# A change to a kernel

A Trainium2 kernel in raw Bass. Each change is traced through the code before it is run; then its result is given, and at the end why.

## The inputs

The reference program's inputs, by name, type and shape:

~~~text
L0_attn_x: float32 [2, 1024, 512]
L0_attn_wq: float32 [512, 512]
L0_attn_bq: float32 [512]
L0_attn_wk: float32 [512, 512]
L0_attn_bk: float32 [512]
L0_attn_wv: float32 [512, 512]
L0_attn_bv: float32 [512]
L0_attn_wo: float32 [512, 512]
L0_attn_bo: float32 [512]
L0_ffn_W_router: float32 [512, 8]
L0_ffn_W_gate: float32 [512, 1376]
L0_ffn_W_up: float32 [512, 1376]
L0_ffn_W_down: float32 [1376, 512]
L0_ffn_sA_gate: float32 [512, 8]
L0_ffn_sB_gate: float32 [8, 1376]
L0_ffn_sA_up: float32 [512, 8]
L0_ffn_sB_up: float32 [8, 1376]
L0_ffn_sA_down: float32 [1376, 8]
L0_ffn_sB_down: float32 [8, 512]
L0_ffn_A_gate: float32 [8, 512, 8]
L0_ffn_B_gate: float32 [8, 8, 1376]
L0_ffn_A_up: float32 [8, 512, 8]
L0_ffn_B_up: float32 [8, 8, 1376]
L0_ffn_A_down: float32 [8, 1376, 8]
L0_ffn_B_down: float32 [8, 8, 512]
L0_ffn_expert_bias: float32 [8]
~~~

## The kernel

This version passes the check below. Parts that the changes do not touch are left out, as marked.

~~~python
import math
from contextlib import ExitStack
import concourse.bass as bass
from concourse import mybir
ALU = mybir.AluOpType
ACT = mybir.ActivationFunctionType
AXX = mybir.AxisListType.X
F32 = mybir.dt.float32
F32R = mybir.dt.float32r
P = 128
BATCH, SEQ, D = 2, 1024, 512
TOK = BATCH * SEQ
KD = D // P
TILES = TOK // P
TB = SEQ // P
GT = 4
GN = GT * P
GROUPS = TOK // GN
GB = GROUPS // BATCH
HEADS, DK = 16, 32
E, R = 8, 8
TOP_K = 2
ER = E * R
DFF = 1376
FC = -(-DFF // P)
NZ = 2 * ER + 2 * R + E
AUG = P + 1
UPW = 2 * KD * P
UPB = 2 * 2 * P
UPC = UPW + UPB
DNC = D + ER + R
SH = ER
SL = ER + R
SH2 = 96
EPS_LN, EPS = 1e-5, 1e-8
RSCALE = 1.0 / R
ROUTE_STEPS = 10
INPUTS = {
# ... lines 39 to 43 left out
def program(nc, dram, out, scr_hi, scr_lo, scr_z, scr_att):
    ctx = ExitStack()
    with ctx:
        def sem(name):
            return ctx.enter_context(nc.semaphore(name))
        def sb(name, shape, dt=F32):
            return ctx.enter_context(nc.sbuf_tensor(name, shape, dt))
        ident = sb("ident_sb", [P, P])
        wtok = sb("wtok", [P, TILES, E])
        bdn = sb("bdn", [P, 2, D], F32R)
        up_raw = sb("up_raw", [P, FC, UPC])
        dn_raw = sb("dn_raw", [P, FC, DNC])
        kvacc = sb("kvacc", [P, BATCH, KD, AUG])
        bo_b = sb("bo_b", [P, D])
        bv_b = sb("bv_b", [P, D])
        bq_c = sb("bq_c", [P, KD])
        nbq = sb("nbq", [P, KD])
        base = -(-nc.sbuf_base // 32) * 32
        place = [base]
        def at(name, shape, dt=F32):
            size = 4 * math.prod(shape[1:])
            t = nc.alloc_sbuf_tensor_at(name, shape, dt, offset=place[0])
            place[0] += -(-size // 32) * 32
            assert place[0] <= nc.sbuf_usable_end, (name, place[0])
            return t
        x3_h = at("x3_h", [P, KD, GN], F32R)
        x3_l = at("x3_l", [P, KD, GN], F32R)
        m_h = at("m_h", [P, BATCH, KD, D], F32R)
        wq_at = place[0]
        wq_h = at("wq_h", [P, KD, D], F32R)
        wq_l = at("wq_l", [P, KD, D], F32R)
        qrelu = at("qrelu", [P, GN])
        qexp = at("qexp", [P, 2, GN])
        den = qexp[:, 0, :]
        m_l_at = place[0]
        m_l = at("m_l", [P, BATCH, KD, D], F32R)
        ksel = at("ksel", [P, BATCH, KD, HEADS])
        hrow = at("hrow", [P, KD, P], F32R)
        qf_at = place[0]
# ... lines 83 to 85 left out
        end_at = place[0]
        kcur = at("kcur", [P, KD, HEADS])
        rr = at("rr", [P, GN], F32R)
        x3r = at("x3r", [P, 2, D])
        place[0] = qf_at
        kvm = at("kvm", [P, KD, P])
        kvt_h = at("kvt_h", [P, KD, P], F32R)
        kvt_l = at("kvt_l", [P, KD, P], F32R)
        wo_h = at("wo_h", [P, KD, D], F32R)
        wo_l = at("wo_l", [P, KD, D], F32R)
        assert place[0] <= end_at - 4 * 4 * P
        place[0] = m_l_at
        w_raw = at("w_raw", [P, 2, KD, D])
        raw_end = place[0]
        place[0] = end_at
        hmask = at("hmask", [P, P])
        hcol = at("hcol", [P, KD, HEADS])
        hrow_raw = at("hrow_raw", [P, KD, P])
        bdn_raw = at("bdn_raw", [P, 2, D])
        place[0] = base
        wk_h = at("wk_h", [P, KD, D], F32R)
        wk_l = at("wk_l", [P, KD, D], F32R)
        wv_h = at("wv_h", [P, KD, D], F32R)
# ... lines 109 to 115 left out
        xn = at("xn", [P, D])
        assert place[0] <= m_l_at
        place[0] = raw_end
        xin = at("xin", [P, 2, D])
        kb = at("kb", [P, D])
        krelu = at("krelu", [P, D])
        kexp = at("kexp", [P, D])
        kf = at("kf", [P, 2, D])
        vf = at("vf", [P, 2, KD, AUG])
        stats = at("stats", [P, 6])
# ... lines 126 to 143 left out
        zf = at("zf", [P, 2, ER])
        zs = at("zs", [P, 2, R])
        zst = at("zst", [P, 2, 2, P], F32R)
        assert place[0] <= end_at - 4 * 4 * P
        place[0] = end_at - 4 * 4 * P
        zt = at("zt", [P, 2 * 2, P], F32R)
        assert place[0] <= end_at, (place[0], end_at)
        place[0] = base
# ... lines 152 to 169 left out
        bank = [ctx.enter_context(nc.psum_tensor(f"bank{i}", [P, 512], F32)) for i in range(2)]
        pair = ctx.enter_context(nc.psum_tensor("bank23", [P, 2, 512], F32))
        bank += [pair[:, 0, :], pair[:, 1, :]]
        bank += [ctx.enter_context(nc.psum_tensor(f"bank{i}", [P, 512], F32)) for i in range(4, 8)]
        ps_xt, ps_k, ps_kv, ps_v, ps_z, ps_zt = bank[0], bank[1], pair, bank[4], bank[5], bank[6]
        ps_q, ps_den, ps_exp, ps_att = [bank[0], bank[1]], bank[2], [bank[4], bank[5]], [bank[6], bank[7]]
        ps_out, ps_zd, ps_g, ps_u, ps_t = bank[0:4], bank[4], bank[5], bank[6], bank[7]
        consts_in = sem("consts_in")
# ... lines 178 to 195 left out
        k_ready = sem("k_ready")
        kb_done = sem("kb_done")
# ... lines 198 to 200 left out
        vf_done = sem("vf_done")
        z_ready = sem("z_ready")
# ... lines 203 to 207 left out
        kv_ready = sem("kv_ready")
        kvacc_done = sem("kvacc_done")
        zt_ready = sem("zt_ready")
        zt_done = sem("zt_done")
        scr_x = [sem("scr_x_even"), sem("scr_x_odd")]
# ... lines 213 to 220 left out
        act1 = sem("act1")
        pool1 = sem("pool1")
        s2_in = sem("s2_in")
        up_in = sem("up_in")
        dn_in = sem("dn_in")
        kvm_done = sem("kvm_done")
        kvt_ready = sem("kvt_ready")
        kvt_h_done = sem("kvt_h_done")
        kvt_l_done = sem("kvt_l_done")
        m_ready = sem("m_ready")
        m_h_done = sem("m_h_done")
        m_l_done = sem("m_l_done")
        w2_h = sem("w2_h")
        w2_l = sem("w2_l")
        x3_in = sem("x3_in")
# ... lines 236 to 238 left out
        qexp_done = sem("qexp_done")
        q_done = sem("q_done")
# ... lines 241 to 247 left out
        qnh_done = sem("qnh_done")
        qnl_done = sem("qnl_done")
        att_ready = sem("att_ready")
        x3r_in = [sem("x3r_even"), sem("x3r_odd")]
        xbo_done = sem("xbo_done")
        att_done = sem("att_done")
        att_out = sem("att_out")
# ... lines 255 to 277 left out
        kvb_done = sem("kvb_done")
        bdn_done = sem("bdn_done")
        out_done = sem("out_done")
        def wait(eng, s, value):
            if not isinstance(value, int) or value > 0:
                eng.wait_ge(s, value)
        def tiles(eng, body):
            body(0, 0, 0)
            with eng.Fori(0, TILES // 2 - 2) as p:
                body(2 * p + 1, p, 1)
                body(2 * p + 2, p + 1, 0)
            for t in range(TILES - 3, TILES):
                body(t, t // 2, t % 2)
        def ahead(t, n):
            return not isinstance(t, int) or t + n < TILES
        block = ctx.enter_context(nc.Block())
        @block.sync
        def _(sp):
            def load_x(t, s):
                sp.dma_start(xin[:, s, :], dram["x"][bass.ds(t * P, P), :]).then_inc(xin_done[s], 16)
            load_x(0, 0)
            load_x(1, 1)
            sp.dma_start(ident[:], dram["ident"]).then_inc(ident_in, 16)
            sp.dma_start(w_raw[:, 0], dram["wkT"]).then_inc(wk_in, 16)
            sp.dma_start(w_raw[:, 1], dram["wvT"]).then_inc(wv_in, 16)
            sp.dma_start(a_raw[:], dram["a_all"]).then_inc(a_in, 16)
            sp.wait_ge(ln_done, 1)
            load_x(2, 0)
            def x3_load(g):
                sp.dma_start(x3_h[:].bitcast(F32), scr_hi[:, :, bass.ds(g * GN, GN)]).then_inc(x3_in, 16)
                sp.dma_start(x3_l[:].bitcast(F32), scr_lo[:, :, bass.ds(g * GN, GN)]).then_inc(x3_in, 16)
            def store_z(t):
                sp.wait_ge(zt_done, t + 1)
                sp.dma_start(scr_z[:, :, bass.ds(t * P, P)], zt[:].bitcast(F32)).then_inc(scr_zd, 16)
            def stage1(t, s, more=True):
                if more:
                    sp.wait_ge(ln_done, t + 2)
                    load_x(t + 3, 1 - s)
                sp.wait_ge(xtl, t + 1)
                sp.dma_start(scr_hi[:, :, bass.ds(t * P, P)], xt_h[:, s].bitcast(F32)).then_inc(scr_x[s], 16)
                sp.dma_start(scr_lo[:, :, bass.ds(t * P, P)], xt_l[:, s].bitcast(F32)).then_inc(scr_x[s], 16)
# ... lines 319 to 321 left out
            sp.wait_ge(wset_l, 2)
            sp.dma_start(w_raw[:, 0], dram["woT"]).then_inc(s2_in, 16)
            sp.dma_start(w_raw[:, 1], dram["wqT"]).then_inc(s2_in, 16)
            def load_ffn(c):
                sp.dma_start(up_raw[:, bass.ds(c, 1)], dram["ffn_up"][:, bass.ds(c, 1)]).then_inc(up_in, 16)
                sp.dma_start(dn_raw[:, bass.ds(c, 1)], dram["ffn_dn"][:, bass.ds(c, 1)]).then_inc(dn_in, 16)
            with sp.Fori(0, TILES // 2 - 2) as p:
                stage1(2 * p + 1, 1)
# ... lines 330 to 335 left out
            stage1(TILES - 2, 0, more=False)
            store_z(TILES - 3)
            stage1(TILES - 1, 1, more=False)
            sp.wait_ge(z_ready, TILES)
            for s in range(2):
                sp.wait_ge(scr_x[s], 32 * TILES // 2)
            x3_load(0)
            store_z(TILES - 2)
            store_z(TILES - 1)
            def x4_load(g):
                for i, src in enumerate((scr_hi, scr_lo)):
                    sp.dma_start(x4[:, bass.ds(g % 2, 1), i].rearrange("p o k n -> p (o k) n").bitcast(F32),
                                 src[:, :, bass.ds(g * GN, GN)]).then_inc(x4_in, 16)
            def x3r_load(t, s):
                sp.dma_start(x3r[:, s, :], dram["x"][bass.ds(t * P, P), :]).then_inc(x3r_in[s], 16)
            def att_store(g, more):
                for j in range(GT):
                    t = g * GT + j
                    sp.wait_ge(att_done, t + 1)
                    sp.dma_start(scr_att[bass.ds(t * P, P), :], x3r[:, j % 2, :]).then_inc(att_out, 16)
                    sp.wait_ge(att_out, 16 * (t + 1))
                    if more or j + 2 < GT:
                        x3r_load(t + 2, j % 2)
            sp.wait_ge(bdn_done, 1)
            sp.wait_ge(m_l_done, BATCH * KD)
            x3r_load(0, 0)
            x3r_load(1, 1)
            sp.wait_ge(q_ready, KD)
            x3_load(1)
            early = TILES // 2 - 2
            for c in range(early, FC - GROUPS + 2):
                load_ffn(c)
            with sp.Fori(0, GROUPS - 2) as g:
                sp.wait_ge(q_ready, KD * (g + 2))
# ... lines 370 to 376 left out
            def z4_load(g):
                sp.dma_start(z4[:].bitcast(F32), scr_z[:, :, bass.ds(g * GN, GN)]).then_inc(z4_in, 16)
            def res_load(g):
                sp.dma_start(res[:], scr_att[bass.ds(g * GN, GN), :].rearrange("(j p) n -> p j n", p=P)).then_inc(res_in, 16)
            def store(g):
                for j in range(GT):
# ... lines 383 to 398 left out
        def _(pool):
# ... lines 400 to 422 left out
            def route(t):
# ... lines 424 to 439 left out
                tt(wtok[:, bass.ds(t, 1), :].rearrange("p o e -> p (o e)"), sel[:], ssum[:, 0:1].to_broadcast([P, E]),
                   ALU.mult).then_inc(route_done, 1)
            rstd_of(0)
            rstd_of(1)
# ... lines 444 to 448 left out
            def key_sums(g):
                wait(pool, den_ready, g)
                nc.gpsimd.tensor_copy(kcur[:], ksel[:, bass.ds(g // GB, 1)].rearrange("p o k n -> p (o k) n")
                                      ).then_inc(kcur_done, 1)
            def residual(g):
                for j in range(GT):
                    pool.wait_ge(x3r_in[j % 2], 16 * (2 * g + j // 2 + 1))
                    nc.gpsimd.tensor_tensor(x3r[:, j % 2, :], x3r[:, j % 2, :], bo_b[:], ALU.add).then_inc(xbo_done, 1)
            pool.wait_ge(bdn_done, 1)
            pool.wait_ge(m_l_done, BATCH * KD)
            key_sums(0)
            with pool.Fori(1, GROUPS) as g:
                key_sums(g)
                residual(g - 1)
            residual(GROUPS - 1)
        @block.scalar
        def _(act):
            def round_to(dst, src):
                return nc.scalar.activation(dst, src, ACT.Copy)
            def shared_cols(st):
                return st[:, :, 1, SH:].rearrange("p a (b c) -> p a b c", c=32)[:, :, :, 0:R]
            def tokens_hi(t, s, uses):
                act.wait_ge(xt_ready, t + 1)
                wait(act, scr_x[s], 32 * uses)
                round_to(xt_h[:, s].rearrange("p k n -> p (k n)"), ps_xt[:]).then_inc(xth, 1)
            def lora_hi(t):
                act.wait_ge(zf_done, t + 1)
                round_to(zst[:, :, :, 0:ER], zf[:].unsqueeze(2).to_broadcast([P, 2, 2, ER]))
                round_to(shared_cols(zst), zs[:].unsqueeze(2).to_broadcast([P, 2, 2, R])).then_inc(zhi_done, 1)
            def lora_out(t):
                act.wait_ge(zt_ready, t + 1)
                act.wait_ge(scr_zd, 16 * (t + 1))
                round_to(zt[:].rearrange("p k n -> p (k n)"), ps_zt[:]).then_inc(zt_done, 1)
            def stage1(t, half, s):
                act.wait_ge(kb_done, t + 1)
                nc.scalar.activation(krelu[:], kb[:], ACT.Relu, scale=-1.0).then_inc(act1, 1)
                act.wait_ge(act1, t + 1)
                wait(act, kf_done, t)
                nc.scalar.activation(kexp[:], krelu[:], ACT.Exp, scale=-1.0).then_inc(kexp_done, 1)
                if ahead(t, 1):
                    tokens_hi(t + 1, 1 - s, half + s)
                act.wait_ge(v_ready, t + 1)
                round_to(vf[:, s, :, 0:P], ps_v[:].rearrange("p (k n) -> p k n", n=P)).then_inc(vf_done, 1)
                if not (isinstance(t, int) and t == 0):
                    lora_hi(t - 1)
                act.wait_ge(zraw_done, t + 1)
                nc.scalar.activation(rexp[:], zraw[:, NZ - E:], ACT.Exp, scale=-1.0).then_inc(rexp_done, 1)
                if not (isinstance(t, int) and t == 0):
                    lora_out(t - 1)
            act.sem_inc(scr_zd, 16)
            tokens_hi(0, 0, 0)
            act.wait_ge(wk_in, 16)
            round_to(wk_h[:], w_raw[:, 0]).then_inc(wset_h, 1)
            act.wait_ge(wv_in, 16)
            round_to(wv_h[:], w_raw[:, 1]).then_inc(wset_h, 1)
            act.wait_ge(a_in, 16)
            round_to(a_h[:], a_raw[:]).then_inc(wset_h, 1)
            act.wait_ge(cleared, 1)
            tiles(act, stage1)
            lora_hi(TILES - 1)
            lora_out(TILES - 1)
            act.wait_ge(s2_in, 96)
            act.wait_ge(kv_ready, TILES)
            act.wait_ge(kvm_done, 1)
            round_to(wo_h[:], w_raw[:, 0]).then_inc(w2_h, 1)
            for b in range(BATCH):
                act.wait_ge(kvt_ready, b + 1)
                wait(act, m_ready, b * KD)
                round_to(kvt_h[:].rearrange("p k n -> p (k n)"), ps_zt[:]).then_inc(kvt_h_done, 1)
                if b == 0:
                    round_to(wq_h[:], w_raw[:, 1]).then_inc(w2_h, 1)
                for c in range(KD):
                    act.wait_ge(m_ready, b * KD + c + 1)
                    round_to(m_h[:, b, c], [ps_k, ps_v][c % 2][:]).then_inc(m_h_done, 1)
            round_to(hrow[:], hrow_raw[:]).then_inc(w2_h, 1)
            round_to(bdn[:], bdn_raw[:]).then_inc(w2_h, 1)
            def queries(g):
                for c in range(KD):
                    n = g * KD + c
                    act.wait_ge(q_ready, n + 1)
                    wait(act, qexp_done, n)
                    nc.scalar.activation(qrelu[:], ps_q[c % 2][:], ACT.Relu, scale=-1.0,
                                         bias=nbq[:, c:c + 1]).then_inc(qrelu_done, 1)
                    act.wait_ge(qrelu_done, n + 1)
                    wait(act, q_done, n - 1)
                    nc.scalar.activation(qexp[:, c % 2, :], qrelu[:], ACT.Exp, scale=-1.0).then_inc(qexp_done, 1)
            def normalised(g):
                act.wait_ge(rden_done, g + 1)
                round_to(rr[0:HEADS, :], den[0:HEADS, :]).then_inc(rr_h, 1)
                wait(act, att_ready, g * GT)
                for c in range(KD):
                    act.wait_ge(qn_done, g * KD + c + 1)
                    round_to(qn_h[:, c, :], qf[:, c, :]).then_inc(qnh_done, 1)
            act.wait_ge(m_l_done, BATCH * KD)
            act.wait_ge(rr_clear, 1)
            queries(0)
            normalised(0)
# ... lines 546 to 548 left out
            def split_up(c, s, through):
                act.wait_ge(u_ready, through + 1)
                round_to(up_h[:, s, :], up_raw[:, bass.ds(c, 1), :].rearrange("p o n -> p (o n)")).then_inc(uph_done, 1)
            def split_dn(c, s, through):
                act.wait_ge(d_done, through + 1)
                round_to(dn_h[:, s, :], dn_raw[:, bass.ds(c, 1), :].rearrange("p o n -> p (o n)")).then_inc(dnh_done, 1)
            def chunk(n, c, s, first=False, last=False, before=None):
                if not last:
                    split_up(c + 1, 1 - s, n)
# ... lines 558 to 604 left out
        def _(dve):
            def sub(dst, a, b):
                return nc.vector.tensor_tensor(dst, a, b.bitcast(F32), ALU.subtract)
            def clear():
                nc.vector.memset(kvacc[:], 0.0).then_inc(kvacc_done, 1)
                nc.vector.memset(zst[:].bitcast(F32), 0.0)
                nc.vector.memset(vf[:, :, :, P:AUG], 1.0).then_inc(cleared, 1)
                dve.wait_ge(cleared, 1)
# ... lines 613 to 628 left out
            def key_values(t, pair):
                dve.wait_ge(kv_ready, t + 1)
                acc = kvacc[:, bass.ds(pair // (TB // 2), 1)].rearrange("p o (a b) n -> p (o a) (b n)", b=2)
                nc.vector.tensor_tensor(acc, acc, ps_kv[:, :, 0:2 * AUG], ALU.add).then_inc(kvacc_done, 1)
                dve.wait_ge(kvacc_done, pair + 2)
# ... lines 634 to 636 left out
            def compare(t):
                dve.wait_ge(rden1_done, t + 1)
                nc.vector.reciprocal(score[:], rden1[:]).then_inc(score_done, 1)
                dve.wait_ge(score_done, 2 * t + 1)
                nc.vector.tensor_tensor(biased[:], score[:], eb_b[:], ALU.add).then_inc(score_done, 1)
                dve.wait_ge(score_done, 2 * t + 2)
                other = biased[:].unsqueeze(1).to_broadcast([P, E, E])
                own = biased[:].unsqueeze(2).to_broadcast([P, E, E])
                nc.vector.tensor_tensor(gt[:], other, own, ALU.is_gt)
                nc.vector.tensor_tensor(eq[:], other, own, ALU.is_equal).then_inc(ahead_done, 1)
            def select(t):
                dve.wait_ge(rank_done, t + 1)
                nc.vector.scalar_tensor_tensor(sel[:], rank[:], float(TOP_K), score[:], ALU.is_lt, ALU.mult
                                               ).then_inc(sel_done, 1)
            def lora_weighted(t):
                dve.wait_ge(route_done, t + 1)
                nc.vector.tensor_scalar(zs[:], zraw[:, 2 * ER:2 * ER + 2 * R].rearrange("p (a r) -> p a r", a=2),
                                        RSCALE, None, ALU.mult)
                weight = wtok[:, bass.ds(t, 1), :].unsqueeze(3).to_broadcast([P, 1, E, R])
                for a in range(2):
                    last = nc.vector.tensor_tensor(
                        zf[:, a:a + 1].rearrange("p a (e r) -> p a e r", e=E),
                        zraw[:, a * ER:(a + 1) * ER].rearrange("p (a e r) -> p a e r", a=1, e=E), weight, ALU.mult)
                last.then_inc(zf_done, 1)
            def lora_lo(t):
                dve.wait_ge(zf_done, t + 1)
                dve.wait_ge(zhi_done, t + 1)
                stack_lo(zst, zf, zs).then_inc(zst_done, 1)
            def stage1(t, half, s):
                first = isinstance(t, int) and t == 0
                if not first:
                    compare(t - 1)
                    select(t - 1)
                dve.wait_ge(k_ready, t + 1)
                nc.vector.tensor_tensor(kb[:], ps_k[:], bk_b[:], ALU.add).then_inc(kb_done, 1)
                if ahead(t, 2):
                    stats_of(t + 2, s, half + 1)
                dve.wait_ge(kexp_done, t + 1)
                nc.vector.scalar_tensor_tensor(kf[:, s, :], kb[:], 0.0, kexp[:], ALU.max, ALU.add).then_inc(kf_done, 1)
                if ahead(t, 1):
                    tokens_lo(t + 1, 1 - s)
                if not first:
                    lora_weighted(t - 1)
                if ahead(t, 2):
                    normalise(t + 2, s)
                if not first:
                    lora_lo(t - 1)
                dve.wait_ge(z_ready, t + 1)
                nc.vector.tensor_copy(zraw[:], ps_z[:, 0:NZ]).then_inc(zraw_done, 1)
                if s == 0 and not first:
                    key_values(t - 1, half - 1)
# ... lines 688 to 692 left out
            dve.wait_ge(wset_h, 1)
            sub(wk_l[:], w_raw[:, 0], wk_h[:]).then_inc(wset_l, 1)
            dve.wait_ge(wset_h, 2)
            sub(wv_l[:], w_raw[:, 1], wv_h[:]).then_inc(wset_l, 1)
            dve.wait_ge(wset_h, 3)
            sub(a_l[:], a_raw[:], a_h[:]).then_inc(wset_l, 1)
            clear()
            dve.wait_ge(consts_in, 96)
            tiles(dve, stage1)
            compare(TILES - 1)
            select(TILES - 1)
            lora_weighted(TILES - 1)
            lora_lo(TILES - 1)
            key_values(TILES - 1, TILES // 2 - 1)
            dve.wait_ge(s2_in, 96)
            nc.vector.tensor_scalar(nbq[:], bq_c[:], -1.0, None, ALU.mult)
            for b in range(BATCH):
                wait(dve, kvt_ready, b)
                for c in range(KD):
                    nc.vector.scalar_tensor_tensor(kvm[:, c, :], bv_b[:, c * P:(c + 1) * P], kvacc[:, b, c, P:AUG],
                                                   kvacc[:, b, c, 0:P], ALU.mult, ALU.add).then_inc(kvb_done, 1)
                dve.wait_ge(kvb_done, (b + 1) * KD)
                nc.vector.tensor_tensor(kvm[:], kvm[:], hmask[:].unsqueeze(1).to_broadcast([P, KD, P]),
                                        ALU.mult).then_inc(kvm_done, 1)
                nc.vector.tensor_tensor(ksel[:, b], hcol[:], kvacc[:, b, :, P:AUG].to_broadcast([P, KD, HEADS]), ALU.mult)
                if b == 0:
                    dve.wait_ge(w2_h, 1)
                    dve.wait_ge(zt_done, TILES)
                    sub(wo_l[:], w_raw[:, 0], wo_h[:]).then_inc(w2_l, 1)
                dve.wait_ge(kvt_h_done, b + 1)
                sub(kvt_l[:].rearrange("p k n -> p (k n)"), ps_zt[:], kvt_h[:].rearrange("p k n -> p (k n)")
                    ).then_inc(kvt_l_done, 1)
                for c in range(KD):
                    dve.wait_ge(m_h_done, b * KD + c + 1)
                    if b == 0 and c == 0:
                        dve.wait_ge(w2_h, 2)
                        sub(wq_l[:], w_raw[:, 1], wq_h[:]).then_inc(w2_l, 1)
                        dve.wait_ge(w2_l, 2)
                    sub(m_l[:, b, c], [ps_k, ps_v][c % 2][:], m_h[:, b, c]).then_inc(m_l_done, 1)
            dve.wait_ge(w2_h, 4)
            for r0, r1 in ((0, ER), (SH2, P)):
                last = sub(bdn[r0:r1, 1], bdn_raw[r0:r1, 1], bdn[r0:r1, 1])
            last.then_inc(bdn_done, 1)
            def queries(g):
                for c in range(KD):
                    n = g * KD + c
                    dve.wait_ge(qrelu_done, n + 1)
                    nc.vector.tensor_scalar(qf[:, c, :], ps_q[c % 2][:], bq_c[:, c:c + 1], 0.0, ALU.add, ALU.max
                                            ).then_inc(qmax_done, 1)
                    dve.wait_ge(qmax_done, n + 1)
                    dve.wait_ge(qexp_done, n + 1)
                    nc.vector.tensor_tensor(qf[:, c, :], qf[:, c, :], qexp[:, c % 2, :], ALU.add).then_inc(q_done, 1)
            def attention(g, js):
                for j in js:
                    t = g * GT + j
                    dve.wait_ge(att_ready, t + 1)
                    dve.wait_ge(xbo_done, t + 1)
                    nc.vector.tensor_tensor(x3r[:, j % 2, :], x3r[:, j % 2, :], ps_att[j % 2][:], ALU.add
                                            ).then_inc(att_done, 1)
            def group(g, first=False):
                queries(g)
                if not first:
                    attention(g - 1, (0, 1))
                dve.wait_ge(den_ready, g + 1)
                nc.vector.tensor_scalar(den[0:HEADS, :], ps_den[0:HEADS, :], EPS, None, ALU.add).then_inc(dene_done, 1)
                dve.wait_ge(dene_done, g + 1)
                nc.vector.reciprocal(den[0:HEADS, :], den[0:HEADS, :]).then_inc(rden_done, 1)
                dve.wait_ge(rden_done, g + 1)
                dve.wait_ge(rr_h, g + 1)
                sub(rr[DK:DK + HEADS, :], den[0:HEADS, :], rr[0:HEADS, :]).then_inc(rr_done, 1)
                if not first:
                    attention(g - 1, (2, 3))
# ... lines 765 to 849 left out
        def _(pe):
            def product(dst, lhs, rhs, start, stop, **kw):
                (lh, ll), (rh, rl) = lhs, rhs
                nc.tensor.matmul(dst, lh, rh, start=start, stop=False, **kw)
                nc.tensor.matmul(dst, lh, rl, start=False, stop=False, **kw)
                return nc.tensor.matmul(dst, ll, rh, start=False, stop=stop, **kw)
            def tile_of(dst, s, wh, wl):
                for k in range(KD):
                    last = product(dst, (xt_h[:, s, k, :], xt_l[:, s, k, :]), (wh[:, k, :], wl[:, k, :]),
                                   k == 0, k == KD - 1)
                return last
            def transpose_tokens(t):
                pe.wait_ge(ln_done, t + 1)
                wait(pe, xtl, t)
                for k in range(KD):
                    last = nc.tensor.transpose(ps_xt[:, k * P:(k + 1) * P], xn[:, k * P:(k + 1) * P], ident[:])
                last.then_inc(xt_ready, 1)
            def finish(t, pair, s):
                pe.wait_ge(kf_done, t + 1)
                pe.wait_ge(vf_done, t + 1)
                if s == 0:
                    pe.wait_ge(kvacc_done, pair + 1)
                for c in range(KD):
                    last = nc.tensor.matmul(ps_kv[:, c // 2, (c % 2) * AUG:(c % 2 + 1) * AUG],
                                            kf[:, s, c * P:(c + 1) * P], vf[:, s, c, :],
                                            start=(s == 0 and c % 2 == 0), stop=(s == 1), skip_group_check=True)
                last.then_inc(kv_ready, 1)
                pe.wait_ge(zst_done, t + 1)
                for k in range(4):
                    last = nc.tensor.transpose(ps_zt[:, k * P:(k + 1) * P], zst[:, k // 2, k % 2, :].bitcast(F32), ident[:])
                last.then_inc(zt_ready, 1)
            def stage1(t, half, s):
                first = isinstance(t, int) and t == 0
                pe.wait_ge(xtl, t + 1)
                wait(pe, kb_done, t)
                if first:
                    pe.wait_ge(wset_l, 1)
                tile_of(ps_k[:], s, wk_h, wk_l).then_inc(k_ready, 1)
                if ahead(t, 1):
                    transpose_tokens(t + 1)
                wait(pe, vf_done, t)
                if first:
                    pe.wait_ge(wset_l, 2)
                tile_of(ps_v[:], s, wv_h, wv_l).then_inc(v_ready, 1)
                wait(pe, zraw_done, t)
                if first:
                    pe.wait_ge(wset_l, 3)
                tile_of(ps_z[:, 0:NZ], s, a_h, a_l).then_inc(z_ready, 1)
                if not first:
                    finish(t - 1, half - 1 + s, 1 - s)
            pe.sem_inc(u_ready, 1)
            pe.sem_inc(d_done, 1)
            pe.wait_ge(ident_in, 16)
            transpose_tokens(0)
            tiles(pe, stage1)
            finish(TILES - 1, TILES // 2 - 1, 1)
            for b in range(BATCH):
                pe.wait_ge(kvm_done, b + 1)
                wait(pe, kvt_l_done, b)
                if b == 0:
                    pe.wait_ge(zt_done, TILES)
                for c in range(KD):
                    last = nc.tensor.transpose(ps_zt[:, c * P:(c + 1) * P], kvm[:, c, :], ident[:])
                last.then_inc(kvt_ready, 1)
                pe.wait_ge(kvt_l_done, b + 1)
                pe.wait_ge(w2_l, 1)
                for c in range(KD):
                    wait(pe, m_l_done, b * KD + c - 1)
                    product([ps_k, ps_v][c % 2][:], (kvt_h[:, c, :], kvt_l[:, c, :]), (wo_h[:, c, :], wo_l[:, c, :]),
                            True, True).then_inc(m_ready, 1)
            def queries(g):
                pe.wait_ge(x3_in, 32 * (g + 1))
                for c in range(KD):
                    wait(pe, qmax_done, g * KD + c - 1)
                    for k in range(KD):
                        cols = slice(c * P, (c + 1) * P)
                        last = product(ps_q[c % 2][:], (wq_h[:, k, cols], wq_l[:, k, cols]), (x3_h[:, k, :], x3_l[:, k, :]),
                                       k == 0, k == KD - 1)
                    last.then_inc(q_ready, 1)
            def denominators(g):
                pe.wait_ge(kcur_done, g + 1)
                pe.wait_ge(q_done, (g + 1) * KD)
                wait(pe, rden_done, g)
                for c in range(KD):
                    last = nc.tensor.matmul(ps_den[0:HEADS, :], kcur[:, c, :], qf[:, c, :], start=(c == 0), stop=(c == KD - 1))
                last.then_inc(den_ready, 1)
            def expand(g):
                pe.wait_ge(rr_done, g + 1)
                for c in range(KD):
                    wait(pe, qn_done, g * KD + c - 1)
                    nc.tensor.matmul(ps_exp[c % 2][:], hrow[:, c, :], rr[:], start=True, stop=True).then_inc(exp_ready, 1)
            def attention(g, js):
                pe.wait_ge(qnl_done, (g + 1) * KD)
                for j in js:
                    t = g * GT + j
                    if j >= 2:
                        pe.wait_ge(att_done, t - 1)
                    for c in range(KD):
                        rhs = [m[:, bass.ds(g // GB, 1), c, :].rearrange("p o n -> p (o n)") for m in (m_h, m_l)]
                        cols = slice(j * P, (j + 1) * P)
                        last = product(ps_att[j % 2][:], (qn_h[:, c, cols], qn_l[:, c, cols]), rhs, c == 0, c == KD - 1)
                    last.then_inc(att_ready, 1)
            pe.wait_ge(w2_l, 2)
            pe.wait_ge(m_l_done, BATCH * KD)
            queries(0)
            denominators(0)
            pe.wait_ge(w2_h, 3)
            expand(0)
            with pe.Fori(1, GROUPS) as g:
                queries(g)
                attention(g - 1, (0, 1))
                denominators(g)
                attention(g - 1, (2, 3))
                expand(g)
            attention(GROUPS - 1, range(GT))
            def gate_or_up(g, n, s, a, first=False):
                dst, free, ready = ((ps_g, silu_done, g_ready), (ps_u, h_done, u_ready))[a]
                pe.wait_ge(upl_done, n + 1)
# ... lines 968 to 981 left out
            def gate_up(g, n, s):
                gate_or_up(g, n, s, 0)
                gate_or_up(g, n, s, 1)
# ... lines 985 to 1046 left out
def kernel(**inputs):
# ... lines 1048 to 1053 left out
    def chunked(w):
        return np.ascontiguousarray(w.reshape(-1, P, w.shape[1]).transpose(1, 0, 2))
# ... lines 1056 to 1059 left out
    def experts_in(a):
        return a.transpose(1, 0, 2).reshape(a.shape[1], ER)
    def experts_out(b):
        return b.reshape(ER, b.shape[2])
# ... lines 1064 to 1100 left out
    for name, shape in INPUTS.items():
        feeds[f"in_{name}"] = np.ascontiguousarray(arrays[name])
        assert feeds[f"in_{name}"].shape == shape
        dram[name] = nc.dram_tensor(f"in_{name}", shape, F32, kind="ExternalInput").ap()
    out = nc.dram_tensor("out_0", (TOK, D), F32, kind="ExternalOutput").ap()
    scr_hi = nc.dram_tensor("scr_hi", (P, KD, TOK), F32, kind="Internal").ap()
    scr_lo = nc.dram_tensor("scr_lo", (P, KD, TOK), F32, kind="Internal").ap()
    scr_z = nc.dram_tensor("scr_z", (P, 4, TOK), F32, kind="Internal").ap()
    scr_att = nc.dram_tensor("scr_att", (TOK, D), F32, kind="Internal").ap()
# ... lines 1110 to 1113 left out
~~~

## The check

Each version is built for the chip and then run in the instruction-level simulator with its race detector on. The run must end, and the outputs must be finite and agree with the reference within bounds. A version can fail by a data race, a semaphore race, a deadlock, NaN or inf, wrong values, a read of memory that it has not written, or a refusal by the build. The simulator fills memory that was never written with NaN and refuses most reads of bytes that still belong to an earlier tile. The race detector takes semaphore waits and drains, with what follows from them, as order. Queue order serves between TensorE's matmuls and transposes, except in the row-tile case below; on another engine it does not order a compute instruction's write after an earlier compute instruction's read, whatever the distance. It also counts as data races, when nothing orders them, two engines on one PSUM bank and 32-partition quadrant, reads included; two matmuls from different row tiles of one tiling mode into one bank and quadrant; and two Pool instructions in which different Q7 cores both read or both write the same 16 partitions, the cores being counted from each operand's start partition. A wait on an engine's compute instruction covers its earlier compute instructions. Most reads of SBUF or PSUM bytes last written under another tensor's name are refused, padding included.

## Change 1, to the kernel above

~~~diff
--- before.py
+++ after.py
@@ -51,28 +51,33 @@
         ident = sb("ident_sb", [P, P])
         wtok = sb("wtok", [P, TILES, E])
         bdn = sb("bdn", [P, 2, D], F32R)
-        up_raw = sb("up_raw", [P, FC, UPC])
         dn_raw = sb("dn_raw", [P, FC, DNC])
         kvacc = sb("kvacc", [P, BATCH, KD, AUG])
         bo_b = sb("bo_b", [P, D])
-        bv_b = sb("bv_b", [P, D])
         bq_c = sb("bq_c", [P, KD])
         nbq = sb("nbq", [P, KD])
-        base = -(-nc.sbuf_base // 32) * 32
-        place = [base]
+        place = [-(-nc.sbuf_base // 32) * 32]
         def at(name, shape, dt=F32):
             size = 4 * math.prod(shape[1:])
             t = nc.alloc_sbuf_tensor_at(name, shape, dt, offset=place[0])
             place[0] += -(-size // 32) * 32
             assert place[0] <= nc.sbuf_usable_end, (name, place[0])
             return t
+        up_at = place[0]
+        up_raw = at("up_raw", [P, FC, UPC])
+        base = place[0]
+        LATE = -(-2 * KD * D // UPC)
+        place[0] = up_at + 4 * (FC - LATE) * UPC
+        wo_h = at("wo_h", [P, KD, D], F32R)
+        wo_l = at("wo_l", [P, KD, D], F32R)
+        assert place[0] <= base
+        place[0] = base
         x3_h = at("x3_h", [P, KD, GN], F32R)
         x3_l = at("x3_l", [P, KD, GN], F32R)
         m_h = at("m_h", [P, BATCH, KD, D], F32R)
         wq_at = place[0]
         wq_h = at("wq_h", [P, KD, D], F32R)
         wq_l = at("wq_l", [P, KD, D], F32R)
-        qrelu = at("qrelu", [P, GN])
         qexp = at("qexp", [P, 2, GN])
         den = qexp[:, 0, :]
         m_l_at = place[0]
@@ -86,14 +91,11 @@
         end_at = place[0]
         kcur = at("kcur", [P, KD, HEADS])
         rr = at("rr", [P, GN], F32R)
-        x3r = at("x3r", [P, 2, D])
+        x3r = at("x3r", [P, GT, D])
         place[0] = qf_at
-        kvm = at("kvm", [P, KD, P])
+        kvm = at("kvm", [P, BATCH, KD, P])
         kvt_h = at("kvt_h", [P, KD, P], F32R)
         kvt_l = at("kvt_l", [P, KD, P], F32R)
-        wo_h = at("wo_h", [P, KD, D], F32R)
-        wo_l = at("wo_l", [P, KD, D], F32R)
-        assert place[0] <= end_at - 4 * 4 * P
         place[0] = m_l_at
         w_raw = at("w_raw", [P, 2, KD, D])
         raw_end = place[0]
@@ -102,6 +104,7 @@
         hcol = at("hcol", [P, KD, HEADS])
         hrow_raw = at("hrow_raw", [P, KD, P])
         bdn_raw = at("bdn_raw", [P, 2, D])
+        bv_b = at("bv_b", [P, D])
         place[0] = base
         wk_h = at("wk_h", [P, KD, D], F32R)
         wk_l = at("wk_l", [P, KD, D], F32R)
@@ -116,10 +119,12 @@
         xn = at("xn", [P, D])
         assert place[0] <= m_l_at
         place[0] = raw_end
+        kexp = at("kexp", [P, D])
+        assert place[0] <= qf_at
+        place[0] = qf_at
         xin = at("xin", [P, 2, D])
         kb = at("kb", [P, D])
         krelu = at("krelu", [P, D])
-        kexp = at("kexp", [P, D])
         kf = at("kf", [P, 2, D])
         vf = at("vf", [P, 2, KD, AUG])
         stats = at("stats", [P, 6])
@@ -144,8 +149,6 @@
         zf = at("zf", [P, 2, ER])
         zs = at("zs", [P, 2, R])
         zst = at("zst", [P, 2, 2, P], F32R)
-        assert place[0] <= end_at - 4 * 4 * P
-        place[0] = end_at - 4 * 4 * P
         zt = at("zt", [P, 2 * 2, P], F32R)
         assert place[0] <= end_at, (place[0], end_at)
         place[0] = base
@@ -171,6 +174,7 @@
         pair = ctx.enter_context(nc.psum_tensor("bank23", [P, 2, 512], F32))
         bank += [pair[:, 0, :], pair[:, 1, :]]
         bank += [ctx.enter_context(nc.psum_tensor(f"bank{i}", [P, 512], F32)) for i in range(4, 8)]
+        ps_kvt = bank[0]
         ps_xt, ps_k, ps_kv, ps_v, ps_z, ps_zt = bank[0], bank[1], pair, bank[4], bank[5], bank[6]
         ps_q, ps_den, ps_exp, ps_att = [bank[0], bank[1]], bank[2], [bank[4], bank[5]], [bank[6], bank[7]]
         ps_out, ps_zd, ps_g, ps_u, ps_t = bank[0:4], bank[4], bank[5], bank[6], bank[7]
@@ -221,6 +225,8 @@
         act1 = sem("act1")
         pool1 = sem("pool1")
         s2_in = sem("s2_in")
+        ksel_done = sem("ksel_done")
+        nbq_done = sem("nbq_done")
         up_in = sem("up_in")
         dn_in = sem("dn_in")
         kvm_done = sem("kvm_done")
@@ -248,7 +254,7 @@
         qnh_done = sem("qnh_done")
         qnl_done = sem("qnl_done")
         att_ready = sem("att_ready")
-        x3r_in = [sem("x3r_even"), sem("x3r_odd")]
+        x3r_in = [sem(f"x3r_in{j}") for j in range(GT)]
         xbo_done = sem("xbo_done")
         att_done = sem("att_done")
         att_out = sem("att_out")
@@ -281,12 +287,14 @@
         def wait(eng, s, value):
             if not isinstance(value, int) or value > 0:
                 eng.wait_ge(s, value)
-        def tiles(eng, body):
+        def tiles(eng, body, before={}):
             body(0, 0, 0)
             with eng.Fori(0, TILES // 2 - 2) as p:
                 body(2 * p + 1, p, 1)
                 body(2 * p + 2, p + 1, 0)
             for t in range(TILES - 3, TILES):
+                if t in before:
+                    before[t]()
                 body(t, t // 2, t % 2)
         def ahead(t, n):
             return not isinstance(t, int) or t + n < TILES
@@ -336,7 +344,7 @@
             stage1(TILES - 2, 0, more=False)
             store_z(TILES - 3)
             stage1(TILES - 1, 1, more=False)
-            sp.wait_ge(z_ready, TILES)
+            sp.wait_ge(k_ready, TILES)
             for s in range(2):
                 sp.wait_ge(scr_x[s], 32 * TILES // 2)
             x3_load(0)
@@ -352,18 +360,21 @@
                 for j in range(GT):
                     t = g * GT + j
                     sp.wait_ge(att_done, t + 1)
-                    sp.dma_start(scr_att[bass.ds(t * P, P), :], x3r[:, j % 2, :]).then_inc(att_out, 16)
-                    sp.wait_ge(att_out, 16 * (t + 1))
-                    if more or j + 2 < GT:
-                        x3r_load(t + 2, j % 2)
+                    sp.dma_start(scr_att[bass.ds(t * P, P), :], x3r[:, j, :]).then_inc(att_out, 16)
+                if more:
+                    for j in range(GT):
+                        sp.wait_ge(att_out, 16 * (g * GT + j + 1))
+                        x3r_load((g + 1) * GT + j, j)
             sp.wait_ge(bdn_done, 1)
             sp.wait_ge(m_l_done, BATCH * KD)
-            x3r_load(0, 0)
-            x3r_load(1, 1)
+            for j in range(GT):
+                x3r_load(j, j)
             sp.wait_ge(q_ready, KD)
             x3_load(1)
             early = TILES // 2 - 2
-            for c in range(early, FC - GROUPS + 2):
+            for c in range(early, FC - LATE):
+                load_ffn(c)
+            for c in range(FC - LATE, FC - GROUPS + 2):
                 load_ffn(c)
             with sp.Fori(0, GROUPS - 2) as g:
                 sp.wait_ge(q_ready, KD * (g + 2))
@@ -452,15 +463,15 @@
                                       ).then_inc(kcur_done, 1)
             def residual(g):
                 for j in range(GT):
-                    pool.wait_ge(x3r_in[j % 2], 16 * (2 * g + j // 2 + 1))
-                    nc.gpsimd.tensor_tensor(x3r[:, j % 2, :], x3r[:, j % 2, :], bo_b[:], ALU.add).then_inc(xbo_done, 1)
+                    pool.wait_ge(x3r_in[j], 16 * (g + 1))
+                    nc.gpsimd.tensor_tensor(x3r[:, j, :], x3r[:, j, :], bo_b[:], ALU.add).then_inc(xbo_done, 1)
             pool.wait_ge(bdn_done, 1)
-            pool.wait_ge(m_l_done, BATCH * KD)
+            pool.wait_ge(ksel_done, BATCH)
             key_sums(0)
+            residual(0)
             with pool.Fori(1, GROUPS) as g:
                 key_sums(g)
-                residual(g - 1)
-            residual(GROUPS - 1)
+                residual(g)
         @block.scalar
         def _(act):
             def round_to(dst, src):
@@ -504,34 +515,39 @@
             act.wait_ge(a_in, 16)
             round_to(a_h[:], a_raw[:]).then_inc(wset_h, 1)
             act.wait_ge(cleared, 1)
-            tiles(act, stage1)
-            lora_hi(TILES - 1)
-            lora_out(TILES - 1)
-            act.wait_ge(s2_in, 96)
-            act.wait_ge(kv_ready, TILES)
-            act.wait_ge(kvm_done, 1)
-            round_to(wo_h[:], w_raw[:, 0]).then_inc(w2_h, 1)
-            for b in range(BATCH):
+            def before_last_tiles():
+                act.wait_ge(s2_in, 96)
+                round_to(wo_h[:], w_raw[:, 0]).then_inc(w2_h, 1)
+            tiles(act, stage1, {TILES - 3: before_last_tiles})
+            def kvt_hi(b):
                 act.wait_ge(kvt_ready, b + 1)
                 wait(act, m_ready, b * KD)
-                round_to(kvt_h[:].rearrange("p k n -> p (k n)"), ps_zt[:]).then_inc(kvt_h_done, 1)
-                if b == 0:
-                    round_to(wq_h[:], w_raw[:, 1]).then_inc(w2_h, 1)
+                round_to(kvt_h[:].rearrange("p k n -> p (k n)"), ps_kvt[:]).then_inc(kvt_h_done, 1)
+            def m_hi(b):
                 for c in range(KD):
                     act.wait_ge(m_ready, b * KD + c + 1)
                     round_to(m_h[:, b, c], [ps_k, ps_v][c % 2][:]).then_inc(m_h_done, 1)
+            kvt_hi(0)
+            act.wait_ge(z_ready, TILES)
+            for s in range(2):
+                act.wait_ge(scr_x[s], 32 * TILES // 2)
+            round_to(wq_h[:], w_raw[:, 1]).then_inc(w2_h, 1)
+            m_hi(0)
+            kvt_hi(1)
+            lora_hi(TILES - 1)
+            lora_out(TILES - 1)
+            m_hi(1)
             round_to(hrow[:], hrow_raw[:]).then_inc(w2_h, 1)
             round_to(bdn[:], bdn_raw[:]).then_inc(w2_h, 1)
             def queries(g):
                 for c in range(KD):
                     n = g * KD + c
                     act.wait_ge(q_ready, n + 1)
-                    wait(act, qexp_done, n)
-                    nc.scalar.activation(qrelu[:], ps_q[c % 2][:], ACT.Relu, scale=-1.0,
+                    wait(act, q_done, n - 1)
+                    nc.scalar.activation(qexp[:, c % 2, :], ps_q[c % 2][:], ACT.Relu, scale=-1.0,
                                          bias=nbq[:, c:c + 1]).then_inc(qrelu_done, 1)
                     act.wait_ge(qrelu_done, n + 1)
-                    wait(act, q_done, n - 1)
-                    nc.scalar.activation(qexp[:, c % 2, :], qrelu[:], ACT.Exp, scale=-1.0).then_inc(qexp_done, 1)
+                    nc.scalar.activation(qexp[:, c % 2, :], qexp[:, c % 2, :], ACT.Exp, scale=-1.0).then_inc(qexp_done, 1)
             def normalised(g):
                 act.wait_ge(rden_done, g + 1)
                 round_to(rr[0:HEADS, :], den[0:HEADS, :]).then_inc(rr_h, 1)
@@ -539,7 +555,7 @@
                 for c in range(KD):
                     act.wait_ge(qn_done, g * KD + c + 1)
                     round_to(qn_h[:, c, :], qf[:, c, :]).then_inc(qnh_done, 1)
-            act.wait_ge(m_l_done, BATCH * KD)
+            act.wait_ge(nbq_done, 1)
             act.wait_ge(rr_clear, 1)
             queries(0)
             normalised(0)
@@ -698,37 +714,43 @@
             sub(a_l[:], a_raw[:], a_h[:]).then_inc(wset_l, 1)
             clear()
             dve.wait_ge(consts_in, 96)
-            tiles(dve, stage1)
+            def before_last_tiles():
+                dve.wait_ge(w2_h, 1)
+                sub(wo_l[:], w_raw[:, 0], wo_h[:]).then_inc(w2_l, 1)
+            def heads_of(b):
+                for c in range(KD):
+                    nc.vector.scalar_tensor_tensor(kvm[:, b, c, :], bv_b[:, c * P:(c + 1) * P], kvacc[:, b, c, P:AUG],
+                                                   kvacc[:, b, c, 0:P], ALU.mult, ALU.add).then_inc(kvb_done, 1)
+                dve.wait_ge(kvb_done, (b + 1) * KD)
+                nc.vector.tensor_tensor(kvm[:, b], kvm[:, b], hmask[:].unsqueeze(1).to_broadcast([P, KD, P]),
+                                        ALU.mult).then_inc(kvm_done, 1)
+            tiles(dve, stage1, {TILES - 3: before_last_tiles, TILES - 1: lambda: heads_of(0)})
+            key_values(TILES - 1, TILES // 2 - 1)
+            def kvt_lo(b):
+                dve.wait_ge(kvt_h_done, b + 1)
+                sub(kvt_l[:].rearrange("p k n -> p (k n)"), ps_kvt[:], kvt_h[:].rearrange("p k n -> p (k n)")
+                    ).then_inc(kvt_l_done, 1)
+            def m_lo(b, cs):
+                for c in cs:
+                    dve.wait_ge(m_h_done, b * KD + c + 1)
+                    sub(m_l[:, b, c], [ps_k, ps_v][c % 2][:], m_h[:, b, c]).then_inc(m_l_done, 1)
+            kvt_lo(0)
+            heads_of(1)
             compare(TILES - 1)
             select(TILES - 1)
+            m_lo(0, (0, 1))
             lora_weighted(TILES - 1)
+            m_lo(0, (2, 3))
+            kvt_lo(1)
             lora_lo(TILES - 1)
-            key_values(TILES - 1, TILES // 2 - 1)
-            dve.wait_ge(s2_in, 96)
-            nc.vector.tensor_scalar(nbq[:], bq_c[:], -1.0, None, ALU.mult)
+            dve.wait_ge(w2_h, 2)
+            sub(wq_l[:], w_raw[:, 1], wq_h[:]).then_inc(w2_l, 1)
+            dve.wait_ge(w2_l, 2)
+            m_lo(1, range(KD))
             for b in range(BATCH):
-                wait(dve, kvt_ready, b)
-                for c in range(KD):
-                    nc.vector.scalar_tensor_tensor(kvm[:, c, :], bv_b[:, c * P:(c + 1) * P], kvacc[:, b, c, P:AUG],
-                                                   kvacc[:, b, c, 0:P], ALU.mult, ALU.add).then_inc(kvb_done, 1)
-                dve.wait_ge(kvb_done, (b + 1) * KD)
-                nc.vector.tensor_tensor(kvm[:], kvm[:], hmask[:].unsqueeze(1).to_broadcast([P, KD, P]),
-                                        ALU.mult).then_inc(kvm_done, 1)
-                nc.vector.tensor_tensor(ksel[:, b], hcol[:], kvacc[:, b, :, P:AUG].to_broadcast([P, KD, HEADS]), ALU.mult)
-                if b == 0:
-                    dve.wait_ge(w2_h, 1)
-                    dve.wait_ge(zt_done, TILES)
-                    sub(wo_l[:], w_raw[:, 0], wo_h[:]).then_inc(w2_l, 1)
-                dve.wait_ge(kvt_h_done, b + 1)
-                sub(kvt_l[:].rearrange("p k n -> p (k n)"), ps_zt[:], kvt_h[:].rearrange("p k n -> p (k n)")
-                    ).then_inc(kvt_l_done, 1)
-                for c in range(KD):
-                    dve.wait_ge(m_h_done, b * KD + c + 1)
-                    if b == 0 and c == 0:
-                        dve.wait_ge(w2_h, 2)
-                        sub(wq_l[:], w_raw[:, 1], wq_h[:]).then_inc(w2_l, 1)
-                        dve.wait_ge(w2_l, 2)
-                    sub(m_l[:, b, c], [ps_k, ps_v][c % 2][:], m_h[:, b, c]).then_inc(m_l_done, 1)
+                nc.vector.tensor_tensor(ksel[:, b], hcol[:], kvacc[:, b, :, P:AUG].to_broadcast([P, KD, HEADS]), ALU.mult
+                                        ).then_inc(ksel_done, 1)
+            nc.vector.tensor_scalar(nbq[:], bq_c[:], -1.0, None, ALU.mult).then_inc(nbq_done, 1)
             dve.wait_ge(w2_h, 4)
             for r0, r1 in ((0, ER), (SH2, P)):
                 last = sub(bdn[r0:r1, 1], bdn_raw[r0:r1, 1], bdn[r0:r1, 1])
@@ -747,7 +769,7 @@
                     t = g * GT + j
                     dve.wait_ge(att_ready, t + 1)
                     dve.wait_ge(xbo_done, t + 1)
-                    nc.vector.tensor_tensor(x3r[:, j % 2, :], x3r[:, j % 2, :], ps_att[j % 2][:], ALU.add
+                    nc.vector.tensor_tensor(x3r[:, j, :], x3r[:, j, :], ps_att[j % 2][:], ALU.add
                                             ).then_inc(att_done, 1)
             def group(g, first=False):
                 queries(g)
@@ -864,7 +886,7 @@
                 for k in range(KD):
                     last = nc.tensor.transpose(ps_xt[:, k * P:(k + 1) * P], xn[:, k * P:(k + 1) * P], ident[:])
                 last.then_inc(xt_ready, 1)
-            def finish(t, pair, s):
+            def keys_by_values(t, pair, s):
                 pe.wait_ge(kf_done, t + 1)
                 pe.wait_ge(vf_done, t + 1)
                 if s == 0:
@@ -874,6 +896,7 @@
                                             kf[:, s, c * P:(c + 1) * P], vf[:, s, c, :],
                                             start=(s == 0 and c % 2 == 0), stop=(s == 1), skip_group_check=True)
                 last.then_inc(kv_ready, 1)
+            def lora_transposed(t):
                 pe.wait_ge(zst_done, t + 1)
                 for k in range(4):
                     last = nc.tensor.transpose(ps_zt[:, k * P:(k + 1) * P], zst[:, k // 2, k % 2, :].bitcast(F32), ident[:])
@@ -896,30 +919,38 @@
                     pe.wait_ge(wset_l, 3)
                 tile_of(ps_z[:, 0:NZ], s, a_h, a_l).then_inc(z_ready, 1)
                 if not first:
-                    finish(t - 1, half - 1 + s, 1 - s)
+                    keys_by_values(t - 1, half - 1 + s, 1 - s)
+                    lora_transposed(t - 1)
             pe.sem_inc(u_ready, 1)
             pe.sem_inc(d_done, 1)
             pe.wait_ge(ident_in, 16)
             transpose_tokens(0)
             tiles(pe, stage1)
-            finish(TILES - 1, TILES // 2 - 1, 1)
-            for b in range(BATCH):
+            def kv_transposed(b):
                 pe.wait_ge(kvm_done, b + 1)
                 wait(pe, kvt_l_done, b)
-                if b == 0:
-                    pe.wait_ge(zt_done, TILES)
                 for c in range(KD):
-                    last = nc.tensor.transpose(ps_zt[:, c * P:(c + 1) * P], kvm[:, c, :], ident[:])
+                    last = nc.tensor.transpose(ps_kvt[:, c * P:(c + 1) * P], kvm[:, b, c, :], ident[:])
                 last.then_inc(kvt_ready, 1)
+            def m_of(b):
                 pe.wait_ge(kvt_l_done, b + 1)
                 pe.wait_ge(w2_l, 1)
                 for c in range(KD):
                     wait(pe, m_l_done, b * KD + c - 1)
                     product([ps_k, ps_v][c % 2][:], (kvt_h[:, c, :], kvt_l[:, c, :]), (wo_h[:, c, :], wo_l[:, c, :]),
                             True, True).then_inc(m_ready, 1)
-            def queries(g):
-                pe.wait_ge(x3_in, 32 * (g + 1))
-                for c in range(KD):
+            kv_transposed(0)
+            keys_by_values(TILES - 1, TILES // 2 - 1, 1)
+            pe.wait_ge(kb_done, TILES)
+            pe.wait_ge(vf_done, TILES)
+            m_of(0)
+            kv_transposed(1)
+            lora_transposed(TILES - 1)
+            m_of(1)
+            def queries(g, cs=range(KD)):
+                if 0 in cs:
+                    pe.wait_ge(x3_in, 32 * (g + 1))
+                for c in cs:
                     wait(pe, qmax_done, g * KD + c - 1)
                     for k in range(KD):
                         cols = slice(c * P, (c + 1) * P)
@@ -933,9 +964,9 @@
                 for c in range(KD):
                     last = nc.tensor.matmul(ps_den[0:HEADS, :], kcur[:, c, :], qf[:, c, :], start=(c == 0), stop=(c == KD - 1))
                 last.then_inc(den_ready, 1)
-            def expand(g):
+            def expand(g, cs):
                 pe.wait_ge(rr_done, g + 1)
-                for c in range(KD):
+                for c in cs:
                     wait(pe, qn_done, g * KD + c - 1)
                     nc.tensor.matmul(ps_exp[c % 2][:], hrow[:, c, :], rr[:], start=True, stop=True).then_inc(exp_ready, 1)
             def attention(g, js):
@@ -954,13 +985,21 @@
             queries(0)
             denominators(0)
             pe.wait_ge(w2_h, 3)
-            expand(0)
-            with pe.Fori(1, GROUPS) as g:
-                queries(g)
+            expand(0, (0, 1))
+            queries(1, (0,))
+            expand(0, (2, 3))
+            def group3(g, more=True):
+                queries(g, (1, 2, 3))
                 attention(g - 1, (0, 1))
                 denominators(g)
                 attention(g - 1, (2, 3))
-                expand(g)
+                expand(g, (0, 1))
+                if more:
+                    queries(g + 1, (0,))
+                expand(g, (2, 3))
+            with pe.Fori(1, GROUPS - 1) as g:
+                group3(g)
+            group3(GROUPS - 1, more=False)
             attention(GROUPS - 1, range(GT))
             def gate_or_up(g, n, s, a, first=False):
                 dst, free, ready = ((ps_g, silu_done, g_ready), (ps_u, h_done, u_ready))[a]
~~~

### Trace

1. The diff in order.
- Layout: `up_raw` moves into the placed area. `wo_h`/`wo_l` lie on its last `LATE` chunks. `qrelu` goes, `x3r` gets GT slots, `kvm` gets a batch axis, `bv_b` joins the late area. `kexp` sits at `raw_end`, `xin` and the rest at `qf_at`, `zt` follows `zst`.
- PSUM: `ps_kvt` is bank 0.
- Semaphores: `ksel_done` and `nbq_done` are new; `x3r_in` becomes four.
- `tiles` takes hooks. SP waits on `k_ready` before `x3_load(0)`. `att_store` issues four stores, then waits. The FFN load loop is split.
- Pool: `residual(g)` follows `key_sums(g)`.
- ACT, DVE, PE: the stage 1 tail is reordered, `qexp` is used in place, and `queries(g+1, (0,))` moves up.

2. Layout.
- UPC = 1024 + 512 = 1536 and FC = 11, so `up_raw` is 67584 bytes. LATE = ceil(4096/1536) = 3.
- `wo_h` starts at 4·8·1536 = 49152 and the pair ends at 65536, under 67584.
- SP loads chunks 8 to 10 only after `sp.wait_ge(m_l_done, BATCH * KD)`, which follows every PE read of wo through `m_ready` and `m_h_done`.
- `base` to `m_l_at` is now 53248 bytes. Lines 109 to 115 and 126 to 143 are left out, so the totals for `xn` and `zt` cannot be formed.

3. Late area, offsets from `end_at`: `hmask` 0–512, `hcol` to 768, `hrow_raw` to 2816, `bdn_raw` to 6912, `bv_b` to 8960. Over them lie `kcur` 0–256, `rr` to 2304, `x3r` to 10496. Could `x3r_load` overwrite live constants? SP waits `bdn_done` 1, which follows `w2_h` 4 (ACT has read `hrow_raw` and `bdn_raw`) and all DVE reads of `bv_b` and `hcol`. Pool also waits `bdn_done` before `kcur`. Closed.

4. `kvm` on `xin`: `heads_of(0)` runs on DVE before tile 15. Is the earlier DVE read of `xin` ordered, given that DVE queue order does not serve? The body of `normalise` is left out. PE waits `ln_done` 16 in `transpose_tokens(15)` before `z_ready` 15, and DVE waits `z_ready` 15 in tile 14. That orders it, taking `ln_done` as the count at the end of `normalise`. `hmask` is covered by `dve.wait_ge(w2_h, 1)` after ACT's `s2_in` 96.

5. `kvt_h` on `kb`: ACT has waited `zraw_done` 16, which follows DVE's last `kb` read. `kvt_l` on `krelu` follows `kvt_h_done` 1. `ksel` and `hrow` on `kexp` follow `kf_done` 16 through PE and `m_ready`. These hold.

6. Bank 0: `kv_transposed(0)` follows PE's `xtl` 16, so ACT and DVE have left `ps_xt`. ACT reads `ps_kvt`, then DVE after `kvt_h_done`. `kv_transposed(1)` waits `kvt_l_done` 1. Banks 1 and 4 are protected by `kb_done` 16 and `vf_done` 16 before `m_of(0)`. No collision.

7. Does the tail deadlock?
- PE `m_of(0)` c=3 needs `m_l_done` 2. DVE gives it in `m_lo(0, (0, 1))`, after `m_h_done` 2.
- ACT's `m_hi(0)` needs only `z_ready` 16, the `scr_x` totals and `m_ready`.
- `kvt_hi(1)` needs `kvt_ready` 2, after `heads_of(1)`. `lora_hi(15)` needs `zf_done` 16, given before DVE's `kvt_lo(1)`.
- `lora_out(15)` needs `zt_ready` 16 and `scr_zd` 256. SP gives the latter by `store_z(14)`, which follows `x3_load(0)`.
- `m_of(1)` waits 3, 4, 5, 6 on `m_l_done`, and DVE goes on to `m_lo(1, range(KD))`. The chain ends.

8. `w_raw` and `m_l` are the same bytes. `m_l[:, 0]` covers only the wo half, read by ACT and DVE before `m_ready`. `m_l[:, 1]` covers the wq half, and DVE waits `w2_h` 2 and `w2_l` 2 first. `wq_h` waits for the `scr_x` totals and `z_ready` 16. `x3_h`/`x3_l` overlap only wk, so `k_ready` 16 suffices.

9. `qexp` in place: Relu n waits `q_done` n-1, so slot n%2's reader n-2 has finished. Exp waits `qrelu_done` n+1. `den` in slot 0 was last read before `qn_done`, which ACT waits for in `normalised`. Its `nbq` read follows `nbq_done`. Closed.

10. Moved queries: `queries(1, (0,))` needs `x3_in` 64, and SP issues `x3_load(1)` after `q_ready` 4. In `group3(1)`, `queries(2, (0,))` comes after both parts of `attention(0, ...)`, so SP can progress whichever order lines 370 to 376 have. `residual(1)` needs group 1 loads after `att_done` 4; `denominators(2)` needs Pool past that, and `attention(0, (2, 3))` is already issued in `group3(1)`. No cycle.

11. `zt` shifts inside the area later used by `qn_l`. The wait that holds `qn_l` back from `store_z(15)`'s read is in left-out lines; nothing is concluded.

12. `att_store`. Before the change each store was followed at once by `sp.wait_ge(att_out, 16 * (t + 1))`, so only one DMA on `att_out` was in flight. Now, for g=0:
- SP waits `att_done` 1, issues store 0 (`att_out` +16), and likewise stores 1, 2, 3, with no `att_out` wait between.
- Then it waits `att_out` 16 and calls `x3r_load(4, 0)`; then 32 and load 5; 48 and load 6; 64 and load 7.

Can `att_out` ≥ 16 be met by increments other than store 0's? The Trainium skill page on DMA says that a DMA's 16 is made of separate engine completions, that completion is not FIFO per issuing engine, and that with two DMAs in flight on one semaphore an intermediate multiple of 16 can pass before the first has landed.

13. Does anything else order the stores? Store 1 waits only for `att_done` 2, a DVE add, not for store 0's completion. `att_done` 4 does not imply any store complete. So at the wait for 16, up to four stores supply increments; the same holds at 32 and 48. Only the fourth value, 64 (then 128, 192), is a full total.

14. Are other shared DMA semaphores waited on in this way? The printed ones are not: `x3_in` is waited at 32·(g+1) after both loads, `scr_x` at totals, `s2_in` at 96, `scr_zd` serially through `zt_done`. `x3r_in` was widened to one semaphore per slot, while `att_out` stayed single. The middle trip g=1 repeats the fault with 80, 96, 112.

15. Weighing: tail order, banks and in-place exponent close; layout stays open where steps 2, 4 and 11 rest on left-out lines. The surviving fault is `sp.wait_ge(att_out, 16 * (g * GT + j + 1))` for j = 0 to 2 with later stores on the same semaphore already issued. It needs no unlucky schedule to be unordered and is first met in group 0's stores. The forecast is a semaphore race.

Verdict before the run: it fails with a semaphore race (chance of passing: 14 in 100).

### Result

The version failed with a semaphore race.

~~~text
SemaphoreRace: SP (I-3509) waits for semaphore $184 att_out >= 16, which can be met by SP (I-310) (incremented it to 16) and also by SP (I-340) (incremented it to 64): on hardware the wait may pass after either.
~~~

## Trying a fix

Steps 12 and 13 found this fault. I-310 is the first store, bringing `att_out` to 16, and I-340 the fourth, bringing it to 64. The waits for 16, 32 and 48 name no particular store. One wait for the group's full total orders all four slots.

~~~diff
--- before.py
+++ after.py
@@ -362,7 +362,7 @@
                     sp.wait_ge(att_done, t + 1)
                     sp.dma_start(scr_att[bass.ds(t * P, P), :], x3r[:, j, :]).then_inc(att_out, 16)
+                sp.wait_ge(att_out, 16 * GT * (g + 1))
                 if more:
                     for j in range(GT):
-                        sp.wait_ge(att_out, 16 * (g * GT + j + 1))
                         x3r_load((g + 1) * GT + j, j)
             sp.wait_ge(bdn_done, 1)
~~~

At 64, 128, 192 and 256 every store issued so far is counted, and the next group's stores follow the wait, so nothing can stand in for a missing increment. The wait also covers the last group, as the original did, which matters if left-out lines read `scr_att` in program order. A store needs nothing later from SP, so no deadlock comes from it. Left-out placements, such as `zt` against `qn_l`, could still hide another race. Chance of passing: 77 in 100.

The patched version passed the check.

The run confirms that the race on `att_out` is gone; the patched version was not run on a chip. The patch cures the fault and keeps four stores in flight. It gives up reloading slot 0 before store 3 lands. The wait after the last group, where no reload follows, is more order than this message needs. It was added in case left-out lines need it, a guess.

## Why change 1 failed

The Trainium skill's DMA page gives the rule: a DMA's 16 is counted over engines that finish independently, so with several DMAs in flight on one semaphore an intermediate multiple can be reached before the first has landed. In the starting kernel `sp.wait_ge(att_out, 16 * (t + 1))` stood directly after each store, so only one was in flight.

A chip could be harmed too where store 0 and `x3r_load(4, 0)` touch the same bytes through different DMA engines: nothing is ordered across engines, so the load may overwrite slot 0 before store 0 has read it. Within one ring, that is one queue of one engine, the later load's write comes after the earlier store's read. How the two are spread over the engines was not checked, and neither was run on a chip.

The trace in hindsight. The forecast was right. Step 12 decided it, step 13 ruled out `att_done` as order, and step 14 repeated the count for g=1. The message names the first of these waits; it does not reach g=1.

Steps 12 and 13 hold as to the wait on `att_out`.

Step 4 rested on the left-out body of `normalise`. Step 10 left lines 370 to 376 open, and step 11 left the move of `zt` open. Step 2 formed no total for `xn` and `zt`. The patched version keeps those parts unchanged, so the check accepts them; that settles nothing about the chip.

To carry over. When a change lets several DMAs on one semaphore be in flight where each was waited for before the next, check for every wait which increments it does not count. Such an increment is safe when it is ordered after the wait, or after the increments that the wait counted; otherwise the wait has to ask for a total that includes it, or the DMAs need separate semaphores. Where neither order holds, an intermediate multiple of 16 does not show that the first has landed.
